# A change to a kernel

A Trainium2 kernel in raw Bass. Each change is traced through the code before it is run; then its result is given, and at the end why.

## The inputs

From the reference program:

~~~python
kernel_name = 'mk_decoder_preln_d4_seqx_r8_a0a6e4'
~~~

The reference program's inputs, by name, type and shape:

~~~text
x: float32 [16, 128, 128]
ctx_1024: float32 [16, 128, 128]
fside_SxS2_0: float32 [128, 128]
L0_attn_W_attn: float32 [128, 384]
L0_attn_W_proj: float32 [128, 128]
L0_xattn_ifgate_w: float32 [16, 384]
L0_xattn_ifgate_b: float32 [16]
L0_xattn_outnorm_w: float32 [128]
L0_ffn_w_gate: float32 [128, 8]
L0_ffn_w_noise: float32 [128, 8]
L0_ffn_Wd: float32 [8, 128, 64]
L0_ffn_bd: float32 [8, 64]
L0_ffn_Wu: float32 [8, 64, 128]
L0_ffn_bu: float32 [8, 128]
L1_attn_rotation_params: float32 [16, 8]
L1_attn_entangle_params: float32 [16, 8]
L1_xattn_ln_g: float32 [128]
L1_xattn_ln_b: float32 [128]
L1_xattn_cln_g: float32 [128]
L1_xattn_cln_b: float32 [128]
L1_xattn_Wq: float32 [128, 1024]
L1_xattn_Wkv: float32 [128, 128]
L1_xattn_Wo: float32 [1024, 128]
L1_xattn_Wff1: float32 [128, 1024]
L1_xattn_Wff2: float32 [512, 128]
L1_ffn_W1: float32 [512, 128]
L1_ffn_b1: float32 [512]
L1_ffn_W2: float32 [128, 512]
L1_ffn_b2: float32 [128]
L1_ffn_scale: float32 []
L2_attn_W_in: float32 [128, 512]
L2_attn_conv_w: float32 [256, 1, 4]
L2_attn_conv_b: float32 [256]
L2_attn_W_x: float32 [256, 96]
L2_attn_W_dt: float32 [64, 256]
L2_attn_b_dt: float32 [256]
L2_attn_A_log: float32 [256, 16]
L2_attn_D_param: float32 [256]
L2_attn_W_out: float32 [256, 128]
L2_xattn_W_q: float32 [128, 1024]
L2_xattn_W_k: float32 [128, 1024]
L2_xattn_W_v: float32 [128, 1024]
L2_xattn_W_out: float32 [1024, 128]
L2_xattn_b_out: float32 [128]
L2_ffn_w_gate: float32 [352, 128]
L2_ffn_w_up: float32 [352, 128]
L2_ffn_w_down: float32 [128, 352]
L3_attn_Wq: float32 [128, 512]
L3_attn_bq: float32 [512]
L3_attn_Wk: float32 [128, 512]
L3_attn_bk: float32 [512]
L3_attn_Wv: float32 [128, 512]
L3_attn_bv: float32 [512]
L3_attn_Wo: float32 [512, 128]
L3_attn_bo: float32 [128]
L3_attn_alpha: float32 [8, 64]
L3_attn_aug_param: float32 [1, 8, 64]
L3_attn_ln_scale: float32 [128]
L3_attn_ln_bias: float32 [128]
L3_xattn_w: float32 [1, 1, 128]
L3_xattn_u: float32 [1, 1, 128]
L3_ffn_gate_w: float32 [14, 128]
L3_ffn_w1: float32 [14, 128, 256]
L3_ffn_b1: float32 [14, 256]
L3_ffn_w2: float32 [14, 256, 128]
L3_ffn_b2: float32 [14, 128]
~~~

## The kernel

This version passes the check below. Parts that the changes do not touch are left out, as marked.

~~~python
from contextlib import ExitStack
import numpy as np
import concourse.bass as bass
from concourse import mybir
from concourse.alu_op_type import AluOpType as ALU
F32 = mybir.dt.float32
BF16 = mybir.dt.bfloat16
U32 = mybir.dt.uint32
I32 = mybir.dt.int32
ACT = mybir.ActivationFunctionType
AX = mybir.AxisListType
P = 128
NB = 16
D = 128
QUAD = 4
NQ = NB // QUAD
TOK = NB * P
QT = QUAD * P
FP4 = 16
FP4_LINKS = 8
NEG = -1.0e30
# ... lines 22 to 28 stand in the diff
    "l1_xattn": dict(ln_g=(128, 1), ln_b=(128, 1), cln_g=(128, 1), cln_b=(128, 1), wq=(128, 1024), wkk=(128, 128),
                     wv=(128, 64), wo=(128, 1024), wff1=(128, 1024), wff2=(128, 512)),
    "l1_ffn": dict(w1=(128, 512), b1=(128, 4), w2=(128, 512), b2=(1, 128), scale=(128, 1)),
    "l2_mamba": dict(w_in=(128, 512), conv_w=(128, 8), conv_b=(128, 2), w_x=(128, 256), w_bc=(128, 192), w_dt=(128, 256),
                     b_dt=(128, 2), a_log=(128, 32), d_skip=(128, 2), w_out=(128, 256)),
    "l2_xattn": dict(wq=(128, 1024), wk=(128, 1024), wv=(128, 1024), wo=(128, 1024), b_out=(1, 128), bias=(128, 128)),
    "l2_ffn": dict(wg=(128, 384), wu=(128, 384), wd=(128, 352)),
    "l3_attn": dict(wq=(128, 512), wk=(128, 512), wv=(128, 512), bq=(128, 4), bk=(128, 4), bv=(128, 4),
                    wo=(128, 512), bo=(1, 128), alpha=(128, 4), aug=(128, 4), ln_scale=(128, 128),
                    ln_bias=(128, 128), heads=(128, 32)),
    "l3_rwkv": dict(w=(128, 1), u=(128, 1)),
    "l3_moe": dict(gate=(128, 14), w1=(128, 3584), b1=(128, 28), w2=(128, 3584), b2=(14, 128)),
}
EARLY = ("l0_attn", "l0_mlstm", "l0_moe", "l1_attn", "l1_xattn", "l1_ffn")
def spans(group):
    at, out = 0, {}
    for name, (rows, cols) in LAYOUT[group].items():
# ... lines 46 to 49 left out
    _, lo, hi = spans(group)[0][name]
# ... lines 51 to 53 left out
def after(eng, sem, value):
    if whole(value) and value <= 0:
        return
    eng.wait_ge(sem, value)
def heads4(ap):
    return ap.rearrange("p (h k) -> p h k", h=4)
def along(ap, shape):
    return ap.unsqueeze(len(ap.shape)).broadcast_to(shape)
# ... lines 62 to 68 left out
class Scope:
    def __init__(self, nc, G, tag):
        self.nc, self.G, self.tag, self.stack, self.sems = nc, G, tag, ExitStack(), []
# ... lines 72 to 77 left out
    def sb(self, name, shape, dt=F32):
        return self.stack.enter_context(self.nc.sbuf_tensor(f"{self.tag}_{name}", shape, dt))
    def sem(self, name):
        handle = self.nc.alloc_semaphore(f"{self.tag}_{name}")
        self.sems.append(handle)
        return handle
    def block(self):
        return self.stack.enter_context(self.nc.Block())
# ... lines 86 to 93 left out
class Link:
    def __init__(self, eng, sem, base=0):
        self.eng, self.sem, self.base, self.n = eng, sem, base, 0
    def __call__(self, ins):
        self.n += 1
        ins.then_inc(self.sem, 1)
        self.eng.wait_ge(self.sem, self.base + self.n)
    def note(self, ins):
        self.n += 1
        ins.then_inc(self.sem, 1)
    def catch(self):
        self.eng.wait_ge(self.sem, self.base + self.n)
def row_stats(nc, s, src, eps, twice=False):
# ... lines 107 to 116 left out
    def stats_of(dve, half):
# ... lines 118 to 122 left out
        both, apart, spread, apart2 = (small[:, n, bs] for n in range(4))
# ... lines 124 to 150 left out
def layernorm(nc, G, tag, weights, src=None, outT=None, eps=1e-5, gT=None, bT=None, also=None, also_act=None,
# ... lines 152 to 154 left out
    first, G.started = not G.started, True
    spent, G.spent = G.spent, []
    for handle in G.cleared:
        nc.release_semaphore(handle)
    G.cleared = []
    with Scope(nc, G, f"ln_{tag}") as s:
        mean, rs, rstd, stats_of, rstd_of = row_stats(nc, s, src, eps, twice)
        normed, turned, stored = (s.sem(n) for n in ("normed", "turned", "stored"))
        block = s.block()
        @block.sync
        def _(sp):
            if fetch:
                for group in EARLY:
                    sp.wait_ge(G.loaded[group], 16)
                sp.dma_start(G.pack[fetch], G.aps[fetch]).then_inc(G.loaded[fetch], 16)
            clear_spent(nc, G, sp, spent)
            for group in (weights, *more) if weights else ():
                sp.wait_ge(G.loaded[group], 16)
# ... lines 173 to 192 left out
        def _(pool):
            for half in range(2):
                rstd_of(pool, half)
            if also_pool:
                also_pool(pool)
        @block.tensor
        def _(pe):
            if first:
                pe.wait_ge(G.loaded["const"], 16)
            for q in range(NQ):
                pe.wait_ge(normed, QUAD * (q + 1))
                for j in range(QUAD):
                    mm = nc.tensor.transpose(G.ps[:, q, j * P:(j + 1) * P], G.xn[:, q * QUAD + j, :], G.c["ident"])
                mm.then_inc(turned, 1)
        @block.scalar
        def _(act):
            if also_act:
                also_act(act)
            if weights and gT is not None:
                act.wait_ge(G.loaded[weights], 16)
            for q in range(NQ):
                act.wait_ge(turned, q + 1)
                dst, bank = outT[:, q * QUAD:(q + 1) * QUAD, :], heads4(G.ps[:, q, :])
                if gT is None:
                    nc.scalar.copy(dst, bank).then_inc(stored, 1)
                else:
                    nc.scalar.activation(dst, bank, ACT.Identity, bias=bT, scale=gT).then_inc(stored, 1)
class Heads:
    def __init__(self, tag, dv, narrow, v_cols, kvT, proj, end, reader, w, q_cols=P, k_cols=P, scale=None, q_scale=None,
                 b_out=None, mask=None, bias=None, on_keys=None):
        self.tag, self.dv, self.narrow = tag, dv, narrow
        self.q_cols, self.k_cols, self.v_cols, self.kvT = q_cols, k_cols, v_cols, kvT
        self.proj, self.end, self.reader, self.w = proj, end, reader, w
        self.scale, self.q_scale, self.b_out = scale, q_scale, b_out
        self.mask, self.bias, self.on_keys = mask, bias, on_keys
# ... lines 228 to 230 left out
    dv, narrow = cfg.dv, cfg.narrow
# ... lines 232 to 235 left out
        q_sb = s.sb("q", [P, 2, cfg.q_cols])
        k_sb = s.sb("k", [P, 2, cfg.k_cols])
        v_sb = s.sb("v", [P, 2, cfg.v_cols]) if cfg.v_cols else None
        src = s.sb("src", [P, 2, P])
        k_one = s.sb("k_one", [P, 2, 512]) if narrow else None
        biased = s.sb("biased", [P, 2, 512]) if cfg.bias else None
        probs = s.sb("probs", [P, 2, 512])
        probsT = s.sb("probsT", [P, 2, 512])
        neg_max = s.sb("neg_max", [P, 2, 4])
        row_sum = s.sb("row_sum", [P, 2, 16])
        recip = s.sb("recip", [P, 16])
# ... lines 247 to 251 left out
            oT = s.sb("oT", [P, 1, P])[:]
# ... lines 253 to 256 left out
        bank = lambda *ns: [G.ps[:, n, :] for n in ns]
# ... lines 258 to 278 left out
        block = s.block()
# ... lines 280 to 299 left out
            def turn(u, hg):
                after(pe, exped, u + 1)
                after(pe, copied, u + 1 - len(T))
                for g in range(4):
                    mm = nc.tensor.transpose(of(T, hg)[:, g * P:(g + 1) * P],
                                             probs[:, hg % 2, g * P:(g + 1) * P], G.c["ident"])
                mm.then_inc(turned, 1)
# ... lines 307 to 410 left out
                copy = nc.scalar.copy if me == "A" else nc.vector.tensor_copy
# ... lines 412 to 415 left out
            copy = nc.scalar.copy if me == "A" else nc.vector.tensor_copy
# ... lines 417 to 536 left out
    def __init__(self, tag, kvT, w, proj, own_keys, b_out=None, bias=None):
        self.tag, self.kvT, self.w, self.proj, self.own_keys, self.b_out, self.bias = tag, kvT, w, proj, own_keys, b_out, bias
# ... lines 539 to 541 left out
def wide_attention(nc, G, cfg):
    U, DV = 4, 64
    T_LAG, V_LAG = 3, 4
    STEPS = NB * U
    SCALE = DV ** -0.5
    chunks = 8 if cfg.own_keys else 1
    n_proj = len(cfg.proj)
    with Scope(nc, G, cfg.tag) as s:
        q_sb = s.sb("q", [P, 2, 8, P])
        k_sb = s.sb("k", [P, 2, chunks, 2 * P])
        v_sb = s.sb("v", [P, 2, 1024 if cfg.own_keys else DV])
        biased = s.sb("biased", [P, 2, 512]) if cfg.bias else None
        probs = s.sb("probs", [P, 4, 4, P])
        probsT = s.sb("probsT", [P, 2, 4, P])
        neg_max = s.sb("neg_max", [P, 2, 4])
        row_sum = s.sb("row_sum", [P, 4, 4])
        recip = s.sb("recip", [P, 2, 4])
        oT = s.sb("oT", [P, 2, 8, P])
# ... lines 560 to 563 left out
        S_BANK, T_BANK, P_BANK, O_BANK, OUT_BANK = (0, 1), 2, (3, 6), (4, 5), 7
        names = [name for name, *_ in cfg.proj]
        N_Q, N_K, N_V = 2, sum(n[0] == "k" for n in names), sum(n[0] in "v" or n == "kv" for n in names)
        block = s.block()
# ... lines 568 to 581 left out
        def _(pe):
# ... lines 583 to 598 left out
            def scores(t):
# ... lines 600 to 612 left out
            def turn(t):
                pe.wait_ge(normed, t + 1)
                after(pe, copied, t)
                for g in range(4):
                    mm = nc.tensor.transpose(G.ps[:, T_BANK, g * P:(g + 1) * P], probs[:, t % 4, g, :], G.c["ident"])
                mm.then_inc(turned, 1)
            def times_v(t):
# ... lines 620 to 626 left out
                if cfg.own_keys:
                    for g in range(4):
                        rows, h = slice(DV * (g % 2), DV * (g % 2) + DV), wide_head(u, g)
# ... lines 630 to 636 left out
            def finish(b):
                pe.wait_ge(o_copied, 2 * (b + 1))
                after(pe, added, b)
                for c in range(8):
                    mm = nc.tensor.matmul(G.ps[:, OUT_BANK, 0:P], oT[:, b % 2, c, :], cfg.w["o"][:, c * P:(c + 1) * P],
                                          start=c == 0, stop=c == 7 and cfg.b_out is None)
                if cfg.b_out is not None:
                    mm = nc.tensor.matmul(G.ps[:, OUT_BANK, 0:P], G.c["ones_row"], cfg.b_out, start=False, stop=True)
                mm.then_inc(out_made, 1)
# ... lines 646 to 659 left out
        def take(eng, me, n, name, b):
# ... lines 661 to 663 left out
            copy = nc.scalar.copy if me == "A" else nc.vector.tensor_copy
# ... lines 665 to 670 left out
            if name == "kv":
                copy(k_sb[0:DV, b % 2, 0, 0:P], bank[0:DV, 0:P])
                copy(k_sb[DV:P, b % 2, 0, P:2 * P], bank[DV:P, 0:P]).then_inc(k_set, 1)
                copy(v_sb[:, b % 2, :], bank[:, P:P + DV]).then_inc(v_set, 1)
            elif name[0] == "v":
                c0 = 512 * int(name[1])
                copy(v_sb[:, b % 2, c0:c0 + 512], bank).then_inc(v_set, 1)
            elif name[0] == "q":
                c0 = 4 * int(name[1])
                nc.scalar.activation(q_sb[:, b % 2, c0:c0 + 4, :], heads4(bank), ACT.Copy, scale=SCALE).then_inc(q_set, 1)
            else:
                c0 = 4 * int(name[1])
                copy(k_sb[0:DV, b % 2, c0:c0 + 4, 0:P], heads4(bank[0:DV, :]))
                copy(k_sb[DV:P, b % 2, c0:c0 + 4, P:2 * P], heads4(bank[DV:P, :])).then_inc(k_set, 1)
        def take_o(eng, me, t):
            b, u = t // U, t % U
            half = u // 2
            eng.wait_ge(summed, t + 1)
            if b > 1:
                eng.wait_ge(out_made, b - 1)
            copy = nc.scalar.copy if me == "A" else nc.vector.tensor_copy
            copy(oT[:, b % 2, 4 * half:4 * half + 4, :], heads4(G.ps[:, O_BANK[half], :])).then_inc(o_copied, 1)
        @block.scalar
        def _(act):
            for n, name in enumerate(names):
                take(act, "A", n, name, 0)
            for t in range(STEPS + V_LAG + 1):
                if t < STEPS:
                    act.wait_ge(maxed, t + 1)
                    after(act, turned, t - 3)
                    values = biased[:, t % 2, :] if cfg.bias else G.ps[:, S_BANK[t % 2], :]
                    for g in range(4):
                        ins = nc.scalar.activation(probs[:, t % 4, g, :], values[:, g * P:(g + 1) * P], ACT.Exp,
                                                   bias=neg_max[:, t % 2, g:g + 1], accum_out=row_sum[:, t % 4, g:g + 1])
                    ins.then_inc(exped, 1)
# ... lines 706 to 711 left out
        def _(dve):
            nc.vector.memset(k_sb[:], 0.0).then_inc(padded, 1)
# ... lines 714 to 716 left out
            for t in range(STEPS + V_LAG + 2):
                if t < STEPS:
                    dve.wait_ge(scored, t + 1)
                    after(dve, exped, t - 1)
                    values = G.ps[:, S_BANK[t % 2], :]
                    if cfg.bias:
                        nc.vector.tensor_tensor(biased[:, t % 2, :], values, cfg.bias(t % U), ALU.add).then_inc(bias_added, 1)
                        dve.wait_ge(bias_added, t + 1)
                        values = biased[:, t % 2, :]
                    nc.vector.tensor_reduce(neg_max[:, t % 2, :], heads4(values), AX.X, ALU.max, negate=True).then_inc(maxed, 1)
                    for n, name, b in at_step(t):
                        take(dve, "V", n, name, b)
                if T_LAG <= t < STEPS + T_LAG:
                    v = t - T_LAG
                    dve.wait_ge(turned, v + 1)
                    after(dve, summed, v - 1)
                    nc.vector.tensor_copy(probsT[:, v % 2, :, :], heads4(G.ps[:, T_BANK, :])).then_inc(copied, 1)
                if 1 <= t < STEPS + 1:
                    v = t - 1
                    dve.wait_ge(exped, v + 1)
                    after(dve, normed, v - 1)
                    nc.vector.reciprocal(recip[:, v % 2, :], row_sum[:, v % 4, :]).then_inc(inverted, 1)
                v = t - V_LAG
                if not cfg.own_keys and 0 <= v < STEPS and v % 2 == 1:
                    take_o(dve, "V", v)
                if t >= V_LAG + U and (t - V_LAG - U) % U == 1:
                    b = (t - V_LAG - U) // U
                    dve.wait_ge(out_made, b + 1)
                    nc.vector.tensor_tensor(G.x[:, b, :], G.x[:, b, :], G.ps[:, OUT_BANK, 0:P], ALU.add).then_inc(added, 1)
        @block.gpsimd
        def _(pool):
            for t in range(STEPS):
# ... lines 749 to 761 stand in the diff
        q_scale = s.sb("q_scale", [P, 1])
        own = s.sem("own")
# ... lines 764 to 771 stand in the diff
        self.ew = s.sb("ew", [P, 1])
        self.keep = s.sb("keep", [P, QUAD, 2 + P])
        self.ek = s.sb("ek", [P, NB, 2 + P])
        self.ekv = s.sb("ekv", [P, NB, 2 + P])
        self.cur = s.sb("cur", [P, NB, P])
        self.cur_v = s.sb("cur_v", [P, NB, P])
        self.scans = [s.sb(f"scan{n}", [P, QUAD, 2 + P]) for n in range(4)]
        self.num = s.sb("num", [P, QUAD, P])
        self.den = s.sb("den", [P, QUAD, P])
        self.zeroed, self.exped, self.own, self.own_set, self.summed, self.den_set, self.num_set, self.inverted, self.used = (
            s.sem("wkv_" + n) for n in (
                "zeroed", "exped", "own", "own_set", "summed", "den_set", "num_set", "inverted", "used"))
    def exponentials(self, act):
        nc, G = self.nc, self.G
# ... lines 786 to 789 left out
        nc.scalar.activation(self.cur[:], G.ctxT[:], ACT.Exp, bias=self.w["u"]).then_inc(self.exped, 1)
    def earlier_values(self, pool):
        nc, G = self.nc, self.G
        for rows in (self.ek, self.ekv):
            nc.gpsimd.memset(rows[:, :, 0:1], 0.0)
            nc.gpsimd.memset(rows[:, :, 1 + P:2 + P], 0.0)
        pool.wait_ge(self.exped, 1)
# ... lines 797 to 799 left out
    def decay(self, pool):
# ... lines 801 to 806 left out
    def scan(self, dve, q):
# ... lines 808 to 816 left out
        for out, n in ((self.num, 0), (self.den, 1)):
            ins = nc.vector.tensor_tensor(out[:], scans[n][:, :, 0:P], scans[n + 2][:, :, 2:2 + P], ALU.add)
        ins.then_inc(self.summed, 1)
    def add_own(self, pool, q):
        nc, quad = self.nc, slice(q * QUAD, (q + 1) * QUAD)
        pool.wait_ge(self.summed, q + 1)
# ... lines 823 to 825 left out
    def invert(self, dve, q, j):
        dve.wait_ge(self.den_set, q + 1)
        self.nc.vector.reciprocal(self.den[:, j, :], self.den[:, j, :]).then_inc(self.inverted, 1)
    def divide(self, pool, q):
        pool.wait_ge(self.num_set, q + 1)
        pool.wait_ge(self.inverted, QUAD * (q + 1))
# ... lines 832 to 847 left out
def swiglu(nc, G, w, wkv):
    CH = 4
    with Scope(nc, G, "swiglu") as s:
        gate = s.sb("gate", [P, 2, QT])
        hidden = s.sb("hidden", [P, CH, QT])
        made, gated, multiplied, out_made, added = (s.sem(n) for n in ("made", "gated", "multiplied", "out_made", "added"))
        block = s.block()
# ... lines 855 to 879 left out
        def _(act):
            with act.Fori(0, NQ) as q:
                for c in range(CH):
                    act.wait_ge(made, CH * q + c + 1)
                    if c < 2:
                        act.wait_ge(multiplied, CH * q)
                    else:
                        act.wait_ge(multiplied, CH * q + c - 1)
                    nc.scalar.activation(gate[:, c % 2, :], G.ps[:, 2 * (c % 2), :], ACT.Silu).then_inc(gated, 1)
# ... lines 889 to 906 left out
        def _(pool):
            wkv.own_values(pool)
            for q in range(NQ):
                wkv.add_own(pool, q)
                wkv.divide(pool, q)
def l1_ffn(nc, G):
    w = G.w["l1_ffn"]
    K = 32
    layernorm(nc, G, "l1_ffn", "l1_ffn")
    with Scope(nc, G, "l1_ffn") as s:
# ... lines 917 to 923 left out
        zeroed, padded, shifted, staged, low1, low2, w1_set, w2_set, h_made, gelued, out_made, added = (
# ... lines 925 to 930 left out
        block = s.block()
        @block.sync
        def _(sp):
            sp.dma_start(moved[1:K, :, :], G.xn[0:K - 1, :, :]).then_inc(shifted, 16)
# ... lines 935 to 991 left out
                    nc.vector.scalar_tensor_tensor(w1[:, slot, :], G.ps[:, 0, :], w["scale"], w["w1"], ALU.mult,
                                                   ALU.add).then_inc(w1_set, 1)
                    dve.wait_ge(low2, b + 1)
                    after(dve, out_made, b - 1)
                    nc.vector.scalar_tensor_tensor(w2[:, slot, :], G.ps[:, 1, :], w["scale"], w["w2"], ALU.mult,
                                                   ALU.add).then_inc(w2_set, 1)
# ... lines 998 to 1008 left out
        def _(act):
            def body(i, k):
                b, slot = 2 * i + k, k % 2
                if whole(b) and b >= NB:
                    return
                act.wait_ge(h_made, b + 1)
                after(act, out_made, b - 1)
                for c in range(4):
                    ins = nc.scalar.activation(hT[:, slot, c * P:(c + 1) * P], G.ps[:, 2 + slot, c * P:(c + 1) * P],
                                               ACT.Gelu, bias=w["b1"][:, c:c + 1])
                ins.then_inc(gelued, 1)
            bodies(act, body)
# ... lines 1021 to 1023 left out
        bias = s.sb("bias", [P, 16, P])
# ... lines 1025 to 1027 left out
                nc.vector.tensor_scalar(bias[:, i, :], w["bias"], 2.0 ** -(wide_head(i // 4, i % 4) + 1), None, ALU.mult)\
# ... lines 1029 to 1059 left out
    E, CH = 8, 4
# ... lines 1061 to 1067 left out
        total = s.sb("total", [P, NB])
# ... lines 1069 to 1074 left out
         added) = (s.sem(n) for n in ("scored", "own", "padded", "shifted", "exped", "gates_set", "turned", "gatesT_set",
                                      "staged", "made", "relued", "multiplied", "out_made", "added"))
        block = s.block()
# ... lines 1078 to 1084 left out
                mm = nc.tensor.transpose(G.ps[0:E, 4 + b // 4, (b % 4) * P:(b % 4 + 1) * P], gates[:, b, :], G.c["ident"])
# ... lines 1086 to 1152 left out
        def _(pool):
            nc.gpsimd.memset(gatesT[:], 0.0).then_inc(padded, 1)
            nc.gpsimd.memset(gatesT_q[:], 0.0).then_inc(padded, 1)
            pool.wait_ge(gatesT_set, 1)
            with pool.Fori(0, NQ // 2) as i:
                for k in range(2):
                    q = 2 * i + k
                    pool.wait_ge(out_made, 2 * i)
                    nc.gpsimd.tensor_copy(gatesT_q[0:E, k, :].rearrange("p (b t) -> p b t", b=QUAD),
                                          gatesT[0:E, bass.ds(q * QUAD, QUAD), :]).then_inc(staged, 1)
def l0_mlstm(nc, G):
    w = G.w["l0_mlstm"]
    H, DH, CAP, EPS = 8, 16, 15.0, 5e-5
    W = DH + 1
# ... lines 1167 to 1169 left out
    with Scope(nc, G, "l0_mlstm") as s:
# ... lines 1171 to 1173 left out
        zeros = s.sb("zeros", [P, P])
# ... lines 1175 to 1186 left out
        decay = s.sb("decay", [P, 2, H, P])
# ... lines 1188 to 1197 left out
        E_BANK, S_BANK, O_BANK = (0, 1), (2, 3, 4, 5), (6, 7)
        block = s.block()
# ... lines 1200 to 1243 left out
            nc.tensor.transpose(G.ps[:, 6, 0:P], floor_row[:], G.c["ident"]).then_inc(cols_turned, 1)
# ... lines 1245 to 1323 left out
            nc.vector.tensor_scalar(bias15[:], w["bias"], 1.0 / CAP, None, ALU.mult)
# ... lines 1325 to 1328 left out
                link.note(nc.vector.tensor_scalar(minus[:, n, :], G.c["ident"][0:R3, 0:R3], -1.0, None, ALU.mult))
            link.catch()
            nc.vector.tensor_copy(thrice[:], G.c["ident"].rearrange("p (q k) -> p q k", q=NQ).unsqueeze(2)
                                  .broadcast_to([P, NQ, 3, 32])).then_inc(minus_set, 1)
# ... lines 1333 to 1347 left out
            def normalize(pair):
                dve.wait_ge(summed, 2 * (pair + 1))
                after(dve, added, pair - 1)
                sums = G.ps[:, O_BANK[pair % 2], 0:2 * H * W].rearrange("p (b h w) -> p b h w", b=2, w=W)
                link(nc.vector.tensor_reduce(den[:], sums[:, :, :, DH:W], AX.X, ALU.max, apply_absolute_value=True))
                link(nc.vector.scalar_tensor_tensor(den[:], den[:], EPS, floor_col[:, 2 * pair:2 * pair + 2, :], ALU.add, ALU.max))
                link(nc.vector.reciprocal(den[:], den[:]))
                nc.vector.tensor_tensor(hid[:, pair % 2, :, :, :], sums[:, :, :, 0:DH], along(den[:], [P, 2, H, DH]), ALU.mult)\
                  .then_inc(o_read, 1)
# ... lines 1357 to 1395 left out
def l2_mamba(nc, G):
    w = G.w["l2_mamba"]
    NS, TAPS = 16, 4
    M = 2 * NS
# ... lines 1400 to 1407 left out
    with Scope(nc, G, "l2_mamba") as s:
# ... lines 1409 to 1439 left out
        B_BANK, C_BANK, DA_BANK, SUM_BANK, X_BANK = 0, 1, (2, 3), (4, 5), (6, 7)
        XD_BANK, DT_BANK, OUT_BANK, BC_BANK = 6, 6, 6, 7
        block = s.block()
        bank4 = lambda n: heads4(G.ps[:, n, :])
        flat = lambda a: a.rearrange("p b t -> p (b t)")
        at = lambda t: (t // NS, t % NS)
# ... lines 1446 to 1509 left out
                nc.tensor.matmul(G.ps[:, SUM_BANK[half], :], G.c["ident"], hc[:, t % 4, half, :], start=False,
                                 stop=n == NS - 1).then_inc((sum0, sum1)[half], 1)
# ... lines 1512 to 1726 left out
            def add(q):
                dve.wait_ge(out_made, q + 1)
                x = G.x[:, q * QUAD:(q + 1) * QUAD, :]
                nc.vector.tensor_tensor(x, x, bank4(OUT_BANK), ALU.add).then_inc(added, 1)
            for half in range(2):
                nc.vector.tensor_scalar(skip[:, half, :], G.c["ident"], w["d_skip"][:, half:half + 1], None, ALU.mult)
# ... lines 1733 to 1750 left out
                link.note(nc.vector.tensor_scalar(minus[:, n, :], G.c["ident"][0:3 * M, 0:3 * M], -1.0, None, ALU.mult))
# ... lines 1752 to 1822 left out
    scale, inverse = (m[:, 0:n] for m in small)
    blocks = lambda a: a.rearrange("p (n k) -> p n k", k=FP4)
    link(v.tensor_reduce(scale, src, AX.X, ALU.max, apply_absolute_value=True))
# ... lines 1826 to 1835 left out
    I = 352
# ... lines 1837 to 1853 left out
        block = s.block()
# ... lines 1855 to 1901 left out
                    mm = nc.tensor.transpose(G.ps[:, 0, j * P:(j + 1) * P], xq[:, j, :], G.c["ident"])
# ... lines 1903 to 1914 left out
                def turn(j):
                    pe.wait_ge(h_copied, QUAD * q + max(j - 1, 0))
                    for c, (lo, rows) in enumerate(CH):
                        mm = nc.tensor.transpose(G.ps[0:rows, (5, 7)[j % 2], c * P:(c + 1) * P], hid[:, j, lo:lo + rows],
                                                 G.c["ident"])
                    mm.then_inc(h_turned, 1)
# ... lines 1921 to 1968 left out
def l3_attn(nc, G):
    w = G.w["l3_attn"]
    H, DH, CH = 8, 64, 4
    layernorm(nc, G, "l3_attn", "l3_attn")
    with Scope(nc, G, "l3_attn") as s:
        decay = s.sb("decay", [P, CH])
# ... lines 1975 to 2000 left out
        Q_BANK, K_BANK, S_BANK, T_BANK, V_BANK, P_BANK, O_BANK = (0, 1), (2, 3), 4, 5, (6, 4), (7, 5), 3
# ... lines 2002 to 2013 left out
            def project(q, js):
                pe.wait_ge(o_set, CH * (q + 1))
                after(pe, out_copied, q)
                for j in js:
                    for c in range(CH):
                        nc.tensor.matmul(G.ps[:, O_BANK, j * P:(j + 1) * P], o[:, c, j * P:(j + 1) * P],
                                         w["wo"][:, c * D:(c + 1) * D], start=c == 0, stop=False)
                    mm = nc.tensor.matmul(G.ps[:, O_BANK, j * P:(j + 1) * P], G.c["ones_row"], w["bo"], start=False, stop=True)
                if QUAD - 1 in js:
                    mm.then_inc(out_made, 1)
# ... lines 2024 to 2138 left out
            def add(link, q):
                dve.wait_ge(rstd, q + 1)
                for j in range(QUAD):
                    link.note(nc.vector.tensor_scalar(out[:, j, :], out[:, j, :], mean[:, j:j + 1], rs[:, j:j + 1],
                                                      ALU.subtract, ALU.mult))
                link.catch()
                link(nc.vector.tensor_tensor(out[:], out[:], w["ln_scale"].unsqueeze(1).broadcast_to([P, QUAD, D]), ALU.mult))
                link(nc.vector.tensor_tensor(out[:], out[:], w["ln_bias"].unsqueeze(1).broadcast_to([P, QUAD, D]), ALU.add))
                x = G.x[:, bass.ds(q * QUAD, QUAD), :]
                nc.vector.tensor_tensor(x, x, out[:], ALU.add).then_inc(added, 1)
# ... lines 2149 to 2192 left out
        def _(pool):
            nc.gpsimd.memset(neg_half[:], -0.5).then_inc(exponent, 1)
            pool.wait_ge(exponent, 1)
            with pool.Fori(0, NQ) as q:
                pool.wait_ge(var_ready, q + 1)
                nc.gpsimd.tensor_tensor(rs, ve, neg_half[:], ALU.pow).then_inc(rstd, 1)
# ... lines 2199 to 2223 left out
        def _(pool):
            for half in range(2):
                rstd_of(pool, half)
        @block.tensor
        def _(pe):
            for q in range(NQ):
                for j in range(QUAD):
                    mm = nc.tensor.transpose(G.ps[:, q, j * P:(j + 1) * P], G.wkv[:, q * QUAD + j, :], G.c["ident"])
                mm.then_inc(turned, 1)
        @block.scalar
        def _(act):
            for b in range(NB):
                if b % HALF == 0:
                    act.wait_ge(shifted, 1 + b // HALF)
                nc.scalar.activation(r[:, b, :], G.x[:, b, :], ACT.Sigmoid, bias=shift[:, b:b + 1], scale=rs[:, b:b + 1])\
                  .then_inc(r_set, 1)
def l3_moe(nc, G):
# ... lines 2241 to 2243 left out
    with Scope(nc, G, "l3_moe") as s:
# ... lines 2245 to 2306 left out
        def _(pool):
            pool.wait_ge(gatesT_set, 1)
            with pool.Fori(0, NQ) as q:
                pool.wait_ge(bias_made, q)
                nc.gpsimd.tensor_copy(gates_one[:], gatesT[:, bass.ds(q * QUAD, QUAD), :]).then_inc(gated_copied, 1)
        @block.scalar
        def _(act):
# ... lines 2314 to 2318 left out
            with act.Fori(0, NQ) as q:
                for e in range(E):
                    act.wait_ge(h_made, E * q + e + 1)
                    act.wait_ge(y_made, E * q + max(e - 1, 0))
                    for c in range(CH):
                        ins = nc.scalar.activation(hidden[:, e % 2, c, :], G.ps[:, 2 * (e % 2) + c, :], ACT.Gelu,
                                                   bias=w["b1"][:, e * CH + c:e * CH + c + 1])
# ... lines 2326 to 2365 left out
    def _(sp):
        half = NB // 2
        for n in range(2):
            sp.dma_start(G.x[:, n * half:(n + 1) * half, :], aps["x"][:, n * half:(n + 1) * half, :])\
              .then_inc(G.loaded[f"x{n}"], 16)
        for group in LAYOUT:
            if group == "l3_moe":
                continue
            sp.dma_start(G.pack[group], aps[group]).then_inc(G.loaded[group], 16)
            if group == "l0_attn":
                sp.dma_start(G.ctxT[:], aps["ctxT"]).then_inc(G.loaded["ctxT"], 16)
                sp.dma_start(G.ctx1[:], aps["ctx1"]).then_inc(G.loaded["ctx1"], 16)
# ... lines 2378 to 2384 left out
def store(nc, G, out):
    with Scope(nc, G, "store") as s:
        stored = s.sem("stored")
        block = s.block()
        @block.sync
        def _(sp):
            sp.dma_start(out, G.x[:]).then_inc(stored, 16)
            sp.wait_ge(stored, 16)
# ... lines 2393 to 2396 left out
def program(nc, aps, out, sublayers=None):
    stack = ExitStack()
    with stack:
        G = State()
        def sb(name, shape, dt=F32):
            return stack.enter_context(nc.sbuf_tensor(name, shape, dt))
# ... lines 2403 to 2417 left out
        at = 0
        for group in LAYOUT:
            cols, total = spans(group)
# ... lines 2421 to 2437 left out
def constants():
# ... lines 2439 to 2443 left out
    decay = np.where(back >= 0, values[np.clip(back, 0, P - 1)], 0.0)
    later = np.where(back >= 0, 0.0, NEG)
    heads = np.repeat(np.eye(16), 8, axis=0)
    heads16 = np.repeat(np.eye(8), 16, axis=0) / 4.0
    sel_e = np.repeat(np.eye(8), 64, axis=1)
    pairs = np.zeros((P, 8))
    pairs[2 + 2 * np.arange(8), np.arange(8)] = 1.0
    return dict(ident=np.eye(P), mask_qk=later, mask_kq=later.T, decay=decay.T, heads=heads, heads16=heads16, sel_e=sel_e,
                pairs=pairs, rows3=np.tile(np.eye(32), (4, 1)) * (np.arange(P)[:, None] < 96), pair16=np.tile(np.repeat(np.eye(2), 16, axis=0), (4, 1)) / 4.0)
def by_rows(w, rows=P):
    n = w.shape[0] // rows
    return w.reshape(n, rows, -1).transpose(1, 0, 2).reshape(rows, -1)
def by_feature(v, rows=P):
    return v.reshape(-1, rows).T
def heads_of_64(w):
# ... lines 2459 to 2470 stand in the diff
    L["l0_moe"] = dict(wg=a["L0_ffn_w_gate"], wd=a["L0_ffn_Wd"].transpose(1, 0, 2).reshape(D, 512),
                       bd=by_feature(a["L0_ffn_bd"]), wu=by_rows(a["L0_ffn_Wu"].reshape(512, D)), bu=a["L0_ffn_bu"])
    L["l1_attn"] = dict(rot=a["L1_attn_rotation_params"].reshape(D, 1), ent=a["L1_attn_entangle_params"].reshape(D, 1))
    wkv = a["L1_xattn_Wkv"]
    L["l1_xattn"] = dict(ln_g=by_feature(a["L1_xattn_ln_g"]), ln_b=by_feature(a["L1_xattn_ln_b"]),
                         cln_g=by_feature(a["L1_xattn_cln_g"]), cln_b=by_feature(a["L1_xattn_cln_b"]),
                         wq=heads_of_64(a["L1_xattn_Wq"]), wkk=np.tile(wkv[:, :64], (1, 2)), wv=wkv[:, 64:],
                         wo=rows_of_64(a["L1_xattn_Wo"]), wff1=a["L1_xattn_Wff1"], wff2=by_rows(a["L1_xattn_Wff2"]))
    L["l1_ffn"] = dict(w1=a["L1_ffn_W1"].T, b1=by_feature(a["L1_ffn_b1"]), w2=by_rows(a["L1_ffn_W2"].T),
                       b2=a["L1_ffn_b2"][None, :], scale=np.broadcast_to(a["L1_ffn_scale"], (P, 1)))
    L["l2_mamba"] = dict(w_in=a["L2_attn_W_in"], conv_w=by_rows(a["L2_attn_conv_w"].reshape(2 * P, 4)),
                         conv_b=by_feature(a["L2_attn_conv_b"]), w_x=by_rows(bc_first(a["L2_attn_W_x"])),
                         w_bc=by_rows(np.tile(a["L2_attn_W_x"][:, 64:], (1, 3))),
                         w_dt=np.concatenate([np.zeros_like(a["L2_attn_W_dt"]), a["L2_attn_W_dt"]]),
                         b_dt=by_feature(a["L2_attn_b_dt"]), a_log=by_rows(a["L2_attn_A_log"]),
                         d_skip=by_feature(a["L2_attn_D_param"]), w_out=by_rows(a["L2_attn_W_out"]))
    L["l2_xattn"] = dict(wq=heads_of_64(a["L2_xattn_W_q"]), wk=heads_of_64(a["L2_xattn_W_k"]), wv=a["L2_xattn_W_v"],
                         wo=rows_of_64(a["L2_xattn_W_out"]), b_out=a["L2_xattn_b_out"][None, :], bias=a["fside_SxS2_0"])
    rows352 = lambda m: by_rows(np.concatenate([m, np.zeros((384 - 352, D), m.dtype)]))
    L["l2_ffn"] = dict(wg=rows352(a["L2_ffn_w_gate"]), wu=rows352(a["L2_ffn_w_up"]), wd=a["L2_ffn_w_down"])
    heads = np.zeros((P, 4, 8))
# ... lines 2492 to 2494 left out
    L["l3_attn"] = dict(wq=a["L3_attn_Wq"], wk=a["L3_attn_Wk"], wv=a["L3_attn_Wv"], bq=b("bq"), bk=b("bk"), bv=b("bv"),
                        wo=by_rows(a["L3_attn_Wo"]), bo=a["L3_attn_bo"][None, :], alpha=b("alpha"), aug=b("aug_param"),
# ... lines 2497 to 2502 left out
def packed(group, arrays):
    cols, total = spans(group)
# ... lines 2505 to 2528 left out
~~~

## The check

Each version is built for the chip and then run in the instruction-level simulator with its race detector on. The run must end, and the outputs must be finite and agree with the reference within bounds. A version can fail by a data race, a semaphore race, a deadlock, NaN or inf, wrong values, a read of memory that it has not written, or a refusal by the build. The simulator fills memory that was never written with NaN and refuses most reads of bytes that still belong to an earlier tile. The race detector takes semaphore waits and drains, with what follows from them, as order. Queue order serves between TensorE's matmuls and transposes, except in the row-tile case below; on another engine it does not order a compute instruction's write after an earlier compute instruction's read, whatever the distance. It also counts as data races, when nothing orders them, two engines on one PSUM bank and 32-partition quadrant, reads included; two matmuls from different row tiles of one tiling mode into one bank and quadrant; and two Pool instructions in which different Q7 cores both read or both write the same 16 partitions, the cores being counted from each operand's start partition. A wait on an engine's compute instruction covers its earlier compute instructions. Most reads of SBUF or PSUM bytes last written under another tensor's name are refused, padding included.

## Change 1, to the kernel above

~~~diff
--- before.py
+++ after.py
@@ -22,7 +22,7 @@
 LAYOUT = {
     "const": dict(ident=(128, 128), mask_qk=(128, 128), mask_kq=(128, 128), decay=(128, 128),
                   heads=(128, 16), heads16=(128, 8), sel_e=(8, 512), pairs=(128, 8), rows3=(128, 32), pair16=(128, 2)),
-    "l0_attn": dict(wq=(128, 128), wk=(128, 128), wv=(128, 128), wo=(128, 128)),
+    "l0_attn": dict(wq=(128, 128), wk=(128, 128), wv=(128, 128), wo=(128, 512)),
     "l0_mlstm": dict(wg=(128, 48), bias=(128, 2), gain=(128, 128)),
     "l0_moe": dict(wg=(128, 8), wd=(128, 512), bd=(128, 4), wu=(128, 512), bu=(8, 128)),
     "l1_attn": dict(rot=(128, 1), ent=(128, 1)),
@@ -749,13 +749,237 @@
                 pool.wait_ge(inverted, t + 1)
                 nc.gpsimd.tensor_tensor(probs[:, t % 4, :, :], probs[:, t % 4, :, :], along(recip[:, t % 2, :], [P, 4, P]), ALU.mult)\
                   .then_inc(normed, 1)
+def narrow_attention(nc, G, tag, w=None, q_scale=None):
+    H, DH, U, VP = 16, 8, 2, 32
+    SCALE = DH ** -0.5
+    STEPS = NB * U
+    projected = w is not None
+    ON_ACT = 2
+    T_LAG = 3 if projected else 2
+    V_LAG = T_LAG + 1
+    OUT_LAG = V_LAG + (2 if projected else 1)
+    with Scope(nc, G, tag) as s:
+        q_sb = s.sb("q", [P, 2, P])
+        k_sb = s.sb("k", [P, 2, P]) if projected else None
+        v_sb = s.sb("v", [P, 4, H, VP])
+        k_one = s.sb("k_one", [P, 2, 4, P])
+        probs = s.sb("probs", [P, 4, 8, P])
+        probsT = s.sb("probsT", [P, 2, 8, P])
+        neg_max = s.sb("neg_max", [P, 2, 8])
+        row_sum = s.sb("row_sum", [P, 2, 8])
+        row_recip = s.sb("row_recip", [P, 2, 8])
+        recip = s.sb("recip", [P, 2, H])
+        o_sb = s.sb("o", [P, 2, H, DH])
+        oT = s.sb("oT", [P, 2, 4, P])
+        mask4 = s.sb("mask4", [P, 4])
+        (masked, p_made, p_taken, q_set, v_set, k_ready, scored, maxed, exped, row_summed, row_inverted, evened, turned, copied, summed,
+         o_copied, o_turned, inverted, normed, out_made, added) = (s.sem(n) for n in (
+             "masked", "p_made", "p_taken", "q_set", "v_set", "k_ready", "scored", "maxed", "exped", "row_summed", "row_inverted",
+             "evened", "turned", "copied", "summed", "o_copied", "o_turned", "inverted", "normed", "out_made", "added"))
+        O_BANK, X_BANK = 6, 7
+        Q, K, V, E = (slice(n * P, (n + 1) * P) for n in range(4))
+        block = s.block()
+        at = lambda t: (t // U, t % U)
+        s_bank = lambda t: 2 * (t % 2)
+        S_of = lambda t: G.ps[:, s_bank(t):s_bank(t) + 2, :].rearrange("p b n -> p (b n)")
+        T_all = G.ps[:, 4:6, :].rearrange("p b n -> p (b n)")
+        O_of = lambda s_: G.ps[:, O_BANK, 2 * s_ * P:2 * (s_ + 1) * P].rearrange("p (i q) -> p i q", i=2)
+        by_head = lambda a, h: a.rearrange("p (h k) -> p h k", h=h)
+        @block.tensor
+        def _(pe):
+            def project(b):
+                after(pe, p_taken, b)
+                after(pe, added, b - 4)
+                tokens = G.xnT[:, b, :]
+                nc.tensor.matmul(G.ps[:, X_BANK, Q], w["wq"], tokens, start=True, stop=True)
+                nc.tensor.matmul(G.ps[:, X_BANK, K], w["wk"], tokens, start=True, stop=True)
+                nc.tensor.matmul(G.ps[:, X_BANK, V], tokens, w["wv"], start=True, stop=True).then_inc(p_made, 1)
+            def scores(t):
+                b, s_ = at(t)
+                if s_ == 0:
+                    pe.wait_ge(k_ready, b + 1)
+                    pe.wait_ge(q_set, b + 1)
+                after(pe, exped, t - 1)
+                if projected:
+                    for n in range(2):
+                        nc.tensor.matmul(G.ps[:, s_bank(t) + n, :], G.ident_bf[:], G.mask_qk_bf[:].unsqueeze(1).broadcast_to([P, 4, P]),
+                                         start=True, stop=False, skip_group_check=True)
+                for n in range(2):
+                    rows = slice(64 * s_ + 32 * n, 64 * s_ + 32 * n + 32)
+                    mm = nc.tensor.matmul(G.ps[:, s_bank(t) + n, :], q_sb[rows, b % 2, :], k_one[rows, b % 2, :, :],
+                                          start=not projected, stop=True, skip_group_check=True)
+                mm.then_inc(scored, 1)
+            def turn(t):
+                if projected:
+                    pe.wait_ge(evened, t + 1)
+                else:
+                    pe.wait_ge(exped, t + 1)
+                after(pe, copied, t)
+                for g in range(8):
+                    mm = nc.tensor.transpose(T_all[:, g * P:(g + 1) * P], probs[:, t % 4, g, :], G.c["ident"])
+                mm.then_inc(turned, 1)
+            def times_v(t):
+                b, s_ = at(t)
+                pe.wait_ge(copied, t + 1)
+                if s_ == 0:
+                    if projected:
+                        pe.wait_ge(p_taken, b + 1)
+                    else:
+                        pe.wait_ge(v_set, b + 1)
+                after(pe, o_copied, t)
+                for g in range(8):
+                    h, j = 8 * s_ + g, g % 4
+                    mm = nc.tensor.matmul(O_of(s_)[VP * j:VP * (j + 1), g // 4, :], v_sb[:, b % 4, h, :], probsT[:, t % 2, g, :],
+                                          start=True, stop=True, skip_group_check=True)
+                mm.then_inc(summed, 1)
+            def finish(b):
+                pe.wait_ge(o_copied, U * (b + 1))
+                if projected:
+                    pe.wait_ge(p_taken, min(b + 5, NB))
+                    for i in range(4):
+                        mm = nc.tensor.matmul(G.ps[:, X_BANK, E], oT[:, b % 2, i, :], w["wo"][:, i * P:(i + 1) * P],
+                                              start=i == 0, stop=i == 3, skip_group_check=True)
+                    mm.then_inc(out_made, 1)
+                else:
+                    after(pe, normed, b)
+                    for i in range(4):
+                        mm = nc.tensor.transpose(G.ps[:, X_BANK, i * P:(i + 1) * P], oT[:, b % 2, i, :], G.c["ident"])
+                    mm.then_inc(o_turned, 1)
+            if projected:
+                project(0)
+                pe.wait_ge(p_taken, 1)
+            else:
+                pe.wait_ge(masked, 2)
+            for t in range(STEPS + OUT_LAG + 1):
+                b, s_ = at(t)
+                if t < STEPS:
+                    scores(t)
+                if projected and s_ == 0 and b + 1 < NB:
+                    project(b + 1)
+                if T_LAG <= t < STEPS + T_LAG:
+                    turn(t - T_LAG)
+                if V_LAG <= t < STEPS + V_LAG:
+                    times_v(t - V_LAG)
+                v = t - OUT_LAG
+                if 0 <= v < STEPS and v % U == U - 1:
+                    finish(v // U)
+        @block.scalar
+        def _(act):
+            def take(b):
+                act.wait_ge(p_made, b + 1)
+                after(act, scored, U * (b - 1))
+                after(act, k_ready, b - 1)
+                nc.scalar.copy(k_sb[:, b % 2, :], G.ps[:, X_BANK, K])
+                nc.scalar.activation(q_sb[:, b % 2, :], G.ps[:, X_BANK, Q], ACT.Copy, scale=SCALE).then_inc(q_set, 1)
+                after(act, summed, U * (b - 3))
+                nc.scalar.copy(v_sb[:, b % 4, :, 0:DH], by_head(G.ps[:, X_BANK, V], H)).then_inc(p_taken, 1)
+            def take_o(t):
+                b, s_ = at(t)
+                act.wait_ge(summed, t + 1)
+                if projected:
+                    after(act, out_made, b - 1)
+                else:
+                    after(act, o_turned, b - 1)
+                nc.scalar.copy(oT[:, b % 2, 2 * s_:2 * s_ + 2, :], O_of(s_)).then_inc(o_copied, 1)
+            if projected:
+                act.wait_ge(masked, 2)
+                take(0)
+            for t in range(STEPS + V_LAG + 1):
+                b, s_ = at(t)
+                if t < STEPS:
+                    act.wait_ge(maxed, t + 1)
+                    after(act, turned, t - 3)
+                    if projected:
+                        after(act, row_inverted, t - 1)
+                    for g in range(8):
+                        total = row_sum[:, t % 2, g:g + 1] if projected and g < ON_ACT else None
+                        ins = nc.scalar.activation(probs[:, t % 4, g, :], S_of(t)[:, g * P:(g + 1) * P], ACT.Exp,
+                                                   bias=neg_max[:, t % 2, g:g + 1], accum_out=total)
+                    ins.then_inc(exped, 1)
+                if projected and s_ == 0 and b + 1 < NB:
+                    take(b + 1)
+                if V_LAG <= t < STEPS + V_LAG:
+                    take_o(t - V_LAG)
+        @block.vector
+        def _(dve):
+            def sums(t):
+                dve.wait_ge(exped, t + 1)
+                nc.vector.tensor_reduce(row_sum[:, t % 2, ON_ACT:], probs[:, t % 4, ON_ACT:, :], AX.X, ALU.add).then_inc(row_summed, 1)
+                dve.wait_ge(row_summed, t + 1)
+                after(dve, evened, t - 1)
+                nc.vector.reciprocal(row_recip[:, t % 2, :], row_sum[:, t % 2, :]).then_inc(row_inverted, 1)
+            def normalize(b):
+                out = by_head(G.ps[:, X_BANK, :], H)
+                dve.wait_ge(o_turned, b + 1)
+                nc.vector.reciprocal(recip[:, b % 2, :], out[:, :, DH]).then_inc(inverted, 1)
+                dve.wait_ge(inverted, b + 1)
+                nc.vector.tensor_tensor(o_sb[:, b % 2, :, :], out[:, :, 0:DH], along(recip[:, b % 2, :], [P, H, DH]), ALU.mult)\
+                  .then_inc(normed, 1)
+                dve.wait_ge(normed, b + 1)
+                nc.vector.tensor_tensor(G.x[:, b, :], G.x[:, b, :], o_sb[:, b % 2, :, :].rearrange("p h d -> p (h d)"), ALU.add)\
+                  .then_inc(added, 1)
+            def add(b):
+                dve.wait_ge(out_made, b + 1)
+                nc.vector.tensor_tensor(G.x[:, b, :], G.x[:, b, :], G.ps[:, X_BANK, E], ALU.add).then_inc(added, 1)
+            heads = G.c["heads"].rearrange("p (r i) -> p i r", r=4)
+            nc.vector.tensor_reduce(mask4[:], heads, AX.X, ALU.max).then_inc(masked, 1)
+            nc.vector.memset(v_sb[:, :, :, DH:VP], 0.0).then_inc(masked, 1)
+            if not projected:
+                dve.wait_ge(masked, 2)
+                nc.vector.memset(v_sb[:, :, :, DH:DH + 1], 1.0).then_inc(masked, 1)
+            for t in range(STEPS + OUT_LAG + 1):
+                b, s_ = at(t)
+                if t < STEPS:
+                    dve.wait_ge(scored, t + 1)
+                    after(dve, exped, t - 1)
+                    nc.vector.tensor_reduce(neg_max[:, t % 2, :], by_head(S_of(t), 8), AX.X, ALU.max, negate=True).then_inc(maxed, 1)
+                if projected and 1 <= t < STEPS + 1:
+                    sums(t - 1)
+                if T_LAG <= t < STEPS + T_LAG:
+                    v = t - T_LAG
+                    dve.wait_ge(turned, v + 1)
+                    after(dve, summed, v - 1)
+                    if projected:
+                        nc.vector.tensor_tensor(probsT[:, v % 2, :, :], by_head(T_all, 8),
+                                                G.c["decay"].unsqueeze(1).broadcast_to([P, 8, P]), ALU.mult).then_inc(copied, 1)
+                    else:
+                        nc.vector.tensor_copy(probsT[:, v % 2, :, :], by_head(T_all, 8)).then_inc(copied, 1)
+                v = t - OUT_LAG
+                if 0 <= v < STEPS and v % U == U - 1:
+                    if projected:
+                        add(v // U)
+                    else:
+                        normalize(v // U)
+        @block.gpsimd
+        def _(pool):
+            def keys(b):
+                if projected:
+                    pool.wait_ge(q_set, b + 1)
+                    source = k_sb[:, b % 2, :]
+                else:
+                    source = G.xnT[:, b, :]
+                after(pool, scored, U * (b - 1))
+                if not projected:
+                    nc.gpsimd.tensor_tensor(q_sb[:, b % 2, :], source, q_scale.broadcast_to([P, P]), ALU.mult).then_inc(q_set, 1)
+                nc.gpsimd.tensor_tensor(k_one[:, b % 2, :, :], source.unsqueeze(1).broadcast_to([P, 4, P]),
+                                        along(mask4[:], [P, 4, P]), ALU.mult).then_inc(k_ready, 1)
+                if not projected:
+                    after(pool, summed, U * (b - 3))
+                    nc.gpsimd.tensor_copy(v_sb[:, b % 4, :, 0:DH], by_head(G.xn[:, b, :], H)).then_inc(v_set, 1)
+            pool.wait_ge(masked, 2 if projected else 3)
+            keys(0)
+            for t in range(STEPS + 1):
+                b, s_ = at(t)
+                if projected and t > 0:
+                    v = t - 1
+                    pool.wait_ge(row_inverted, v + 1)
+                    part = probs[:, v % 4, :, :]
+                    nc.gpsimd.tensor_tensor(part, part, along(row_recip[:, v % 2, :], [P, 8, P]), ALU.mult).then_inc(evened, 1)
+                if s_ == 0 and b + 1 < NB:
+                    keys(b + 1)
 def l0_attn(nc, G):
     layernorm(nc, G, "l0_attn", "l0_attn")
-    w = G.w["l0_attn"]
-    attention(nc, G, Heads(
-        tag="l0_attn", dv=8, narrow=True, v_cols=P, kvT=G.xnT, proj=[("qk", 0, 2), ("v", 2, 2)], end=[("t0", 3, 0), ("p", 3, 2)],
-        reader=dict(qk="A", v="A", t0="A", p="V"), w=dict(q=w["wq"], k=w["wk"], v=w["wv"], o=w["wo"]), scale=8 ** -0.5,
-        mask=G.mask_qk_bf[:].unsqueeze(1).broadcast_to([P, 4, P]), on_keys=G.c["decay"]))
+    narrow_attention(nc, G, "l0_attn", w=G.w["l0_attn"])
 def l1_attn(nc, G):
     w = G.w["l1_attn"]
     with Scope(nc, G, "l1_attn_in") as s:
@@ -764,8 +988,7 @@
         def prepare(dve):
             nc.vector.scalar_tensor_tensor(q_scale[:], w["rot"], 8 ** -0.5, w["ent"], ALU.mult, ALU.mult).then_inc(own, 1)
         layernorm(nc, G, "l1_attn", "l1_attn", also=prepare)
-        attention(nc, G, Heads(tag="l1_attn", dv=8, narrow=True, v_cols=0, kvT=G.xnT, proj=[], end=[], reader={}, w={},
-                               q_scale=q_scale[:]))
+        narrow_attention(nc, G, "l1_attn", q_scale=q_scale[:])
 class Wkv:
     def __init__(self, nc, G, s):
         self.nc, self.G, self.w = nc, G, G.w["l3_rwkv"]
@@ -2459,12 +2682,16 @@
     return w.reshape(-1, 2, 2, 4, 64).transpose(0, 1, 3, 2, 4).reshape(-1, 1024)
 def rows_of_64(w):
     return by_rows(w.reshape(2, 2, 4, 64, -1).transpose(0, 2, 1, 3, 4).reshape(1024, -1))
+def rows_in_quadrants(w):
+    spread = np.zeros((4, 4, 32, w.shape[1]))
+    spread[:, :, :8] = w.reshape(4, 4, 8, -1)
+    return by_rows(spread.reshape(512, -1))
 def bc_first(w):
     return np.concatenate([w[:, 64:], np.zeros_like(w[:, 64:]), w[:, :64]], axis=1)
 def laid_out(a):
     wa = a["L0_attn_W_attn"]
     L = {"const": constants()}
-    L["l0_attn"] = dict(wq=wa[:, :128], wk=wa[:, 128:256], wv=wa[:, 256:], wo=a["L0_attn_W_proj"])
+    L["l0_attn"] = dict(wq=wa[:, :128], wk=wa[:, 128:256], wv=wa[:, 256:], wo=rows_in_quadrants(a["L0_attn_W_proj"]))
     gates = a["L0_xattn_ifgate_w"]
     L["l0_mlstm"] = dict(wg=by_rows(gates.T), bias=np.tile(a["L0_xattn_ifgate_b"].reshape(2, 8), (1, NB)).T,
                          gain=np.broadcast_to(a["L0_xattn_outnorm_w"], (P, D)))
~~~

### Trace

1. The diff, hunk by hunk.
- `LAYOUT`: `l0_attn.wo` grows from 128 to 512 columns.
- New `narrow_attention`: scratch tensors including `v_sb [P,4,16,32]`, `probs` with 4 slots, `probsT` and `oT` with 2. Score banks 0-1 and 2-3, turn banks 4-5, `O_BANK` 6, `X_BANK` 7, and 21 semaphores.
- `l0_attn` calls it with `w` (projected), `l1_attn` with `q_scale` (not projected).
- `rows_in_quadrants` pads `wo` to 32-row groups, and `laid_out` uses it.

2. Weight layout. `rows_in_quadrants` places head 4i+j at group i, rows 32j to 32j+7. In `times_v`, h = 8s_+g goes to partitions 32*(g%4) and column g//4 of `O_of(s_)`. `take_o` copies that to `oT[:, b%2, 2*s_:2*s_+2]`, so head h lands in chunk h//4. The shapes and head order agree. Padding rows come from the zeroed `v_sb[..., DH:VP]`, and the weights there are zero too, so they add nothing.

3. Score tiles. Do different row tiles share a bank? Because U = 2, s_ equals t%2. Step t = 0 uses rows 0-31 into bank 0 and rows 32-63 into bank 1; t = 1 uses rows 64-95 into bank 2 and 96-127 into bank 3. Each bank sees one 32-row tile. The mask matmul is a full-array one, another tiling mode, and starts the group with `start=True`; the score matmul adds with `start=not projected`. Closed.

4. Score bank reuse. `scores(t)` has `after(pe, exped, t - 1)`: step 2 needs exped 1, so Exp of step 0 is done, and that Exp waited on maxed 1. Bank pair 0-1 is free. Closed.

5. `probs` and row sums. Exp of t = 4 writes slot 0 after turned 1. `row_sum` slot t%2 waits row_inverted t-1, so step 2 waits for step 0's reciprocal. `row_recip` reuse waits `evened` t-1. Pool waits row_inverted before scaling, and `turn` waits `evened`. Pool's in-place multiply keeps each core on its own partitions. Closed.

6. Bank 7 in the projected form, with OUT_LAG = 6. PE runs `project(b)` at t = 2b-2 and `finish(b)` at t = 2b+7. DVE runs `add(b)` at its t = 2b+7.
- First trips: `project(4)` at t = 6, then `finish(0)` at t = 7 waits p_taken 5, so ACT has left the bank. `project(5)` at t = 8 waits added 1. Ordered.
- After `project(15)` at t = 28 no later projection waits on `added`, and `finish` itself does not. `finish(12)` at t = 31 follows `turn(28)`, which waits copied 28. That copy is DVE step 30, after `add(11)` in DVE step 29. Ordered.
- `finish(14)` at t = 35 follows `times_v(31)`, which waits copied 32, DVE step 34, after `add(13)` at step 33. Ordered.

7. Last trip: what orders `finish(15)` at t = 37 after `add(14)`? Turns end at t = 34 and `times_v` at t = 35, so only `pe.wait_ge(o_copied, 32)` and `pe.wait_ge(p_taken, 16)` remain. The 32nd `o_copied` is `take_o(31)` on ACT, which waits summed 32 and out_made 14. Neither depends on `add(14)`, which starts once out_made reaches 15. PE writes `G.ps[:, X_BANK, E]` while DVE may still be reading the same columns. No wait on added 15 exists. This is an unordered write after read in one PSUM bank, which the Trainium skill's PSUM page also describes as a collision between two engines in one bank and quadrant.

8. `v_sb` slots. The writers use `v_sb[:, b % 4, ...]` in `take` and `keys`. The reader is `v_sb[:, b % 2, h, :]` in `times_v`. Blocks 0 and 1 match. Block 2 is written to slot 2 and read from slot 0.

9. Projected consequence. `take(4)` overwrites slot 0 after summed 2, at ACT step 6. PE passes `finish(0)` at t = 7 with p_taken 5, then `times_v(4)` at t = 8 reads slot 0. That pair is ordered, so block 2 multiplies by block 4's values. `take(8)` waits summed 10, and block 6 reads slot 0 after `finish(4)` at t = 15 has waited p_taken 9. No race over `v_sb` here, but finite wrong values for blocks 2, 3, 6, 7 and so on.

10. Unprojected consequence, with T_LAG = 2 and V_LAG = 3. `times_v(4)` is at PE t = 7 and reads slot 0 after `pe.wait_ge(v_set, 3)`. Pool's `keys(4)` writes slot 0 after scored 6 and `after(pool, summed, 2)`. Scored 6 comes from PE step 5 and summed 2 from PE step 4. Could PE have waited for that write? Up to t = 7 its highest `k_ready` wait is 4; k_ready 5 is first needed by `scores(8)`. Could Pool have waited for the read? It would need summed 5. Neither side waits, so Pool's write of `v_sb[:, 0, :, 0:DH]` and PE's read in block 2 are unordered. This repeats for blocks 3 and later.

11. Bank 7 unprojected. `finish(b)` has `after(pe, normed, b)`, so `normalize(b-1)` has finished its PSUM reads. `normalize` waits o_turned b+1. Closed.

12. Bank 6. `times_v(t)` waits o_copied t, so ACT is done with the whole bank before PE writes again, and `take_o` waits summed. `oT` slot reuse waits out_made b-1 or o_turned b-1. Closed.

13. Banks 4-5. `turn(t)` waits copied t, and DVE waits turned v+1; `probsT` reuse waits summed v-1. Closed.

14. Initialisation. `mask4` and the `v_sb` padding are made before masked 2, and the ones column waits masked 2 and gives 3. Pool waits 3 in the unprojected form. ACT and Pool wait 2 in the projected one. Head columns 0:DH are written in slots 0 and 1 before any read of them. No unwritten read follows from the slot mix-up.

15. Operands and space. Pool touches only SBUF. DVE inputs hold at most one PSUM tensor. Matmul outputs stay within one bank, and the 32-column outputs start at 0, 32, 64 and 96. The SBUF total depends on omitted lines and cannot be formed.

16. Weighing. Wrong values from step 9 are certain but are seen only at comparison. The detector meets unordered accesses earlier: the `finish(15)` write against the `add(14)` read of bank 7 in `l0_attn`, then the `v_sb` slot 0 write against the read in `l1_attn`. The forecast is a data race.

Verdict before the run: it fails with a data race (chance of passing: 2 in 100).

### Result

The version failed with a data race.

~~~text
PsumBankConflict: PSUM bank conflict (core 0): DVE READ(ps) and the earlier PE WRITE(ps) both use PSUM bank 7, partitions 0-31, and nothing orders them: the earlier instruction is PE instruction #768 and engine DVE is only synchronized with PE instructions through #764.
Prior Instruction I-1227 :  PE Matmult out=[dt.float32@ps_set+3968:[[4096, 128], [1, 128]]] in=[dt.float32@w_early_set+768:[[7338, 128], [1, 128]], dt.float32@l0_attn_oT_set+896:[[1024, 128], [1, 128]]] start_tensor_calc=False stop_tensor_calc=True tile_size=(128, 128) tile_position=(0, 0)  update:S[l0_attn_out_made]++1
Current Instruction I-2152 : DVE TensorTensor wait:S[l0_attn_out_made]>=15 out=[dt.float32@x_set+1792:[[2048, 128], [1, 128]]] in=[dt.float32@x_set+1792:[[2048, 128], [1, 128]], dt.float32@ps_set+3968:[[4096, 128], [1, 128]]] op=AluOpType.add  update:S[l0_attn_added]++1
~~~

## Trying a fix

Step 7 found it: I-1227, PE #768, ends `finish(15)` in bank 7; I-2152, waiting `out_made` 15, is `add(14)`, synchronized only through #764. `finish` needs an `added` wait. Step 8's printed `v_sb[:, b % 2, h, :]` line occurs 0 times in the version to be patched, so it stays.

~~~diff
--- before.py
+++ after.py
@@ -837,4 +837,5 @@
                 if projected:
                     pe.wait_ge(p_taken, min(b + 5, NB))
+                    after(pe, added, b)
                     for i in range(4):
                         mm = nc.tensor.matmul(G.ps[:, X_BANK, E], oT[:, b % 2, i, :], w["wo"][:, i * P:(i + 1) * P],
~~~

Every projected `finish(b)` now follows `add(b-1)`, which stands in DVE step 2b+5, before PE step 2b+7, and needs only `out_made` b, so no cycle arises. No space or increment is added. The main risk is the `v_sb` read: were it really on `b % 2`, `l1_attn` would fail with a race on slot 0. That the printed line could not be matched leaves its true slot open, though it may already be `b % 4`. Chance of passing: 66 in 100.

The patched version passed the check.

The pass confirms that `finish(15)` lacked the wait for `added` 15; the patched version was not run on a chip. The patch cures the fault; only `finish(15)` gains order, giving up its overlap with `add(14)`. No other printed place needs mending. The try's cause is right, but it wrongly calls `v_sb[:, b % 2, h, :]` step 8's printed line: the printed line reads `v_sb[:, b % 4, h, :]`, so its slot was never open.

## Why change 1 failed

The check's rule decides: two engines on one PSUM bank and quadrant need order. Before the change, `l0_attn` ran through `attention`, whose bank accesses stand mostly in left-out lines; within the new code, `added` waits in `project`, then `copied` waits, covered every `finish` but the last. The Trainium skill's PSUM page says that such an overlap raises `PSUM_COLLISION` and mostly gives the reader wrong data, so on a chip `add(14)` can read wrong data when the two overlap (not run).

The trace in hindsight. Step 7 decided it and holds. Steps 8 to 10 are false. They have "The reader is `v_sb[:, b % 2, h, :]`", while `times_v` reads `v_sb[:, b % 4, h, :]`. Block 2 therefore reads slot 2, slot 0 is reused only by blocks 4, 8 and 12, and for block 4 `after(pool, summed, U * (b - 3))` gives `summed` 2, which covers both steps of block 0. The wrong values and the second race do not exist; the patched version keeps these lines and passes. Step 14's "slot mix-up" and step 16's certain wrong values and second race fall with them. Step 6 skipped `finish(13)`: `copied` 30 comes at DVE step 32, after `add(12)` at step 31.

To carry over. Where a PSUM bank shared by PE and DVE is protected only by waits of other pipeline stages, walk the drain trips after those stages end and find, for each write there, a wait that covers the previous read.
